# Two-layer GraphSAGE mixture of experts with normalised input and top-two gating

A Trainium2 kernel in raw Bass, and a series of changes to it. Each change is traced through the code, then its result is given.

The kernel normalises 1250 rows in ten row tiles, computes top-two softmax gates, and turns the edge list into a count matrix `C` by one-hot matmuls. A fast path adds 64 edge groups into moving windows of `C`, and a slow path chosen at run time builds 27 fixed windows of 48 columns and keeps a remainder in `C_rest`. The tensor engine then runs two graph layers per expert with operands split into high and low fp16 parts, through four `ring` PSUM slots, two `ps_z` and two `ps_a`. The scalar and vector engines evacuate PSUM, rescale weights and add the gated result into `acc`. Beyond the program order of each queue, the order between and within engines comes from hand-written semaphores, six of which start with one `CREDIT`.

## The inputs

The reference program's inputs, by name, type and shape:

~~~text
x: float32 [1250, 512]
src: int32 [40000]
dst: int32 [40000]
L0_gnn_gate_W: float32 [512, 4]
L0_gnn_gate_b: float32 [4]
L0_gnn_Wl: float32 [4, 2, 512, 512]
L0_gnn_bl: float32 [4, 2, 512]
L0_gnn_Wr: float32 [4, 2, 512, 512]
~~~

## The kernel

This version passes the check below.

~~~python
from contextlib import ExitStack
import concourse.bass as bass
from concourse import mybir
ALU = mybir.AluOpType
ACT = mybir.ActivationFunctionType
AX = mybir.AxisListType
F32 = mybir.dt.float32
F16 = mybir.dt.float16
F8 = mybir.dt.float8e4
I32 = mybir.dt.int32
U8 = mybir.dt.uint8
P = 128
WIN = 48
CREDIT = 1
SLOTS = 4
HSCALE = 1024.0
YSCALE = 2.0 ** -24
EXP1 = 1 << 23
TINY = 2.0 ** -60
def sage_moe_kernel(nc, x, src, dst, gate_W, gate_b, Wl, bl, Wr, out):
    N, D = x.shape
    E, L = Wl.shape[0], Wl.shape[1]
    NE = src.shape[0]
    FC = D // P
    NT = (N + P - 1) // P
    ROWS = [min(P, N - t * P) for t in range(NT)]
    TAIL = ROWS[-1]
    CH = 5
    EP = 125
    EG = CH * EP
    G = NE // EG
    assert G * EG == NE and G == 64 and G % SLOTS == 0
    AW = NT * WIN
    assert AW <= 512
    NWIN = (N + WIN - 1) // WIN
    CW = 1300
    assert CW >= N - 1 + WIN and CW >= NWIN * WIN
    NC = [(0, 417), (417, 417), (834, 416)]
    NCW = 417
    L0 = FC * len(NC)
    RING = L0 + NT
    assert RING - SLOTS >= L0 and L0 % 2 == 0 and NT % 2 == 0
    with ExitStack() as ctx:
        def sb(name, shape, dt):
            return ctx.enter_context(nc.sbuf_tensor(name, shape, dt))
        def psum(name, shape, dt=F32):
            return ctx.enter_context(nc.psum_tensor(name, shape, dt))
        def sem(name):
            return ctx.enter_context(nc.semaphore(name))
        ring = [psum(f"ring{i}", [P, 512]) for i in range(SLOTS)]
        ps_z = [psum(f"ps_z{i}", [P, 512]) for i in range(2)]
        ps_a = [psum(f"ps_a{i}", [P, 512]) for i in range(2)]
        C = sb("C", [P, NT * CW], F16)
        C_rest = sb("C_rest", [P, NT * CW], F8)
        hT = sb("hT", [P, 2, FC, N], F16)
        aT = sb("aT", [P, 2, FC, N], F16)
        h1T = sb("h1T", [P, 2, FC, N], F16)
        W16 = sb("W16", [P, L, 2, 2, FC, D], F16)
        W32 = sb("W32", [P, 2, FC * D], F32)
        acc = sb("acc", [P, NT, D], F32)
        y = sb("y", [P, 2, NT, D], F16)
        tmp32 = sb("tmp32", [P, 2, NCW], F32)
        inv_bc = sb("inv_bc", [P, N], F32)
        bias1 = sb("bias1", [P, D], F32)
        zt = sb("zt", [P, 3, D], F32)
        ident = sb("ident", [P, P], F32)
        ones16 = sb("ones16", [P, P], F16)
        iota_i = zt.ap().rearrange("p a d -> p (a d)")[:, 0:AW].bitcast(I32)
        iota16 = sb("iota16", [P, AW], F16)
        minmax = sb("minmax", [G, 2], F32)
        dst_c, shi_c, slo_c = (inv_bc[0:EP, k * CH * G:(k + 1) * CH * G].rearrange("p (c g) -> p c g", c=CH)
                               for k in range(3))
        col_c = sb("col_c", [EP, CH, G], F32)
        row = sb("row", [P, 2, G], F32)
        base_i = sb("base_i", [1, G], I32)
        chk = sb("chk", [1, 3, G], F32)
        chk3 = sb("chk3", [1, 8], F32)
        flag_i = sb("flag_i", [1, 1], I32)
        stats = sb("stats", [P, NT, 6], F32)
        mv = sb("mv", [P, NT, 2], F32)
        rs = sb("rs", [P, 4, NT], F32)
        gW = sb("gW", [P, FC, E], F32)
        gb = sb("gb", [P, E], F32)
        logit = sb("logit", [P, NT, E], F32)
        wins = sb("wins", [P, NT, E], F32)
        beat = sb("beat", [P, 2, NT], F32)
        gmax = sb("gmax", [P, NT, 1], F32)
        gsum = sb("gsum", [P, NT, 1], F32)
        gate = sb("gate", [P, E, NT], F32)
        gate_now = sb("gate_now", [P, NT], F32)
        inv_col = sb("inv_col", [P, NT], F32)
        inv_s = sb("inv_s", [P, NT], F32)
        b_rows = sb("b_rows", [E * FC, P], F32)
        b0T = sb("b0T", [P, E * FC], F32)
        bmax = sb("bmax", [P, E], F32)
        bmaxA = sb("bmaxA", [P, E], F32)
        bs = sb("bs", [P, FC], F32)
        wmax = sb("wmax", [P, 1], F32)
        wmaxA = sb("wmaxA", [P, 1], F32)
        sc = sb("sc", [P, 12], F32)
        done_mark = sb("done_mark", [1, 8], F32)
        hotA = aT.ap().rearrange("p a c n -> p (a c n)")[0:EP, 0:SLOTS * CH * AW].rearrange(
            "p (u c a) -> p u c a", u=SLOTS, c=CH)
        hotB = W16.ap()[:, 1].rearrange("p a b c d -> p (a b c d)")[0:EP, 0:SLOTS * CH * P].rearrange(
            "p (u c b) -> p u c b", u=SLOTS, c=CH)
        w32_flat = W32.ap().rearrange("p a b -> p (a b)")
        def edge_tmp(k):
            return w32_flat[0:G, k * EG:(k + 1) * EG]
        dst_i, src_i, dst_f, shi_f, slo_f = (edge_tmp(k) for k in range(5))
        shi_i = edge_tmp(5)
        mm_bc = w32_flat[0:G, 6 * EG:6 * EG + 2 * EP].rearrange("p (k e) -> p k e", k=2)
        hT32 = h1T.ap().rearrange("p a c n -> p (a c n)").bitcast(F32).rearrange("p (c n) -> p c n", c=FC)
        h32 = zt
        near16 = zt.ap()[:, 1, 0:AW // 2].bitcast(F16).rearrange("p (t n) -> p t n", n=WIN)
        rest8 = zt.ap()[:, 2, 0:AW // 4].bitcast(F8).rearrange("p (t n) -> p t n", n=WIN)
        C3 = C.ap().rearrange("p (t n) -> p t n", t=NT)
        R3 = C_rest.ap().rearrange("p (t n) -> p t n", t=NT)
        names = ("dst_in src_in consts_in w_in b1_in out_done edges_split edges_T win_ready"
                 " ident_ready iota_ready iotas_cast C_zero ones_ready flag_ready dve"
                 " bn_done sqrt_done h1_scale_ready xn_ready h32_ready h16hi_ready h16lo_ready hT_ps hT32_ready hThi_ready hTlo_ready"
                 " gates_ps b0_ps b0_ready exp_done gates_done"
                 " hot_ready counted added slow_hot slow_counted slow_read slow_evac C_ready"
                 " deg_ps inv_ready invcol_ps invcol_ready"
                 " ring_full agg0_scaled agg0_hi agg0_lo"
                 " wmax_ready wmax_all scale_ready Whi_ready Wlo_ready"
                 " l0_read l0_lo y_hi y_lo z_full a_full z_read t_ready relu_ready tile_done bmax_ready bmax_all").split()
        S = {n: sem(n) for n in names}
        x_in = [sem(f"x_in{j}") for j in range(NT // 2)]
        x_rows = x.rearrange("(o n) d -> o n d", o=1)
        Wl_q = Wl.rearrange("e l (c p) d -> (e l) p c d", p=P)
        Wr_q = Wr.rearrange("e l (c p) d -> (e l) p c d", p=P)
        W32v = W32.ap().rearrange("p a (c d) -> p a c d", c=FC)
        QN = E * L
        block = ctx.enter_context(nc.Block())
        @block.sync
        def _(sp):
            sp.dma_start(dst_i.bitcast(I32), dst.rearrange("(g e) -> g e", e=EG)).then_inc(S["dst_in"], 16)
            sp.dma_start(src_i.bitcast(I32), src.rearrange("(g e) -> g e", e=EG)).then_inc(S["src_in"], 16)
            for j in range(NT // 2):
                t = 2 * j
                if ROWS[t + 1] == P:
                    sp.dma_start(acc[:, t:t + 2, :], x[t * P:(t + 2) * P, :].rearrange("(a p) d -> p a d", p=P)
                                 ).then_inc(x_in[j], 16)
                else:
                    sp.dma_start(acc[:, t, :], x[t * P:(t + 1) * P, :]).then_inc(x_in[j], 16)
                    sp.dma_start(acc[0:TAIL, t + 1, :], x[(t + 1) * P:N, :]).then_inc(x_in[j], 16)
            sp.dma_start(gW[:], gate_W.rearrange("(c p) e -> p c e", p=P)).then_inc(S["consts_in"], 16)
            sp.dma_start(gb[:], gate_b.partition_broadcast(P)).then_inc(S["consts_in"], 16)
            for e in range(E):
                sp.dma_start(b_rows[e * FC:(e + 1) * FC, :], bl[e, 0, :].rearrange("(c p) -> c p", p=P)
                             ).then_inc(S["consts_in"], 16)
            sp.wait_ge(S["edges_T"], 1)
            sp.dma_start(W32v[:, 0], Wl_q[0]).then_inc(S["w_in"], 16)
            sp.dma_start(W32v[:, 1], Wr_q[0]).then_inc(S["w_in"], 16)
            def expert_loads(e, last):
                sp.wait_ge(S["Whi_ready"], e * 2 + 1)
                sp.wait_ge(S["Wlo_ready"], e * 2 + 1)
                sp.dma_start(W32v[:, 0], Wl_q[bass.ds(e * 2 + 1, 1)].rearrange("o p c d -> p (o c) d")
                             ).then_inc(S["w_in"], 16)
                sp.dma_start(W32v[:, 1], Wr_q[bass.ds(e * 2 + 1, 1)].rearrange("o p c d -> p (o c) d")
                             ).then_inc(S["w_in"], 16)
                sp.wait_ge(S["z_read"], CREDIT + e * NT)
                sp.dma_start(bias1[:], bl[bass.ds(e, 1), 1, :].rearrange("a d -> (a d)").partition_broadcast(P)
                             ).then_inc(S["b1_in"], 16)
                sp.wait_ge(S["Whi_ready"], e * 2 + 2)
                sp.wait_ge(S["Wlo_ready"], e * 2 + 2)
                if not last:
                    sp.dma_start(W32v[:, 0], Wl_q[bass.ds(e * 2 + 2, 1)].rearrange("o p c d -> p (o c) d")
                                 ).then_inc(S["w_in"], 16)
                    sp.dma_start(W32v[:, 1], Wr_q[bass.ds(e * 2 + 2, 1)].rearrange("o p c d -> p (o c) d")
                                 ).then_inc(S["w_in"], 16)
            with sp.Fori(0, E - 1) as e:
                expert_loads(e, False)
            expert_loads(E - 1, True)
            for t in range(NT):
                sp.wait_ge(S["tile_done"], CREDIT + (E - 1) * NT + t + 1)
                sp.dma_start(out[t * P:t * P + ROWS[t], :], acc[0:ROWS[t], t, :]).then_inc(S["out_done"], 16)
            sp.wait_ge(S["out_done"], 16 * NT)
        @block.gpsimd
        def _(pool):
            nc.gpsimd.memset(ident[:], 0.0).then_inc(S["ident_ready"], 1)
            pool.wait_ge(S["ident_ready"], 1)
            nc.gpsimd.affine_select(out=ident[:], in_=ident[:], compare_op=ALU.not_equal, fill=1.0, base=0,
                                    pattern=[[-1, P]], channel_multiplier=1).then_inc(S["ident_ready"], 1)
            nc.gpsimd.iota(iota_i, pattern=[[1, AW]], base=0, channel_multiplier=0).then_inc(S["iota_ready"], 1)
            nc.gpsimd.memset(C.ap().bitcast(F32), 0.0).then_inc(S["C_zero"], 1)
            pool.wait_ge(S["bmax_ready"], 1)
            nc.gpsimd.partition_all_reduce(bmaxA[:], bmax[:], P, bass.bass_isa.ReduceOp.max
                                           ).then_inc(S["bmax_all"], 1)
            for q in range(QN):
                pool.wait_ge(S["wmax_ready"], q + 1)
                nc.gpsimd.partition_all_reduce(wmaxA[:], wmax[:], P, bass.bass_isa.ReduceOp.max
                                               ).then_inc(S["wmax_all"], 1)
        @block.scalar
        def _(act):
            act.wait_ge(S["bn_done"], 1)
            nc.scalar.activation(rs[:, 1, :], rs[:, 0, :], ACT.Sqrt).then_inc(S["sqrt_done"], 1)
            for t in range(NT):
                r = ROWS[t]
                act.wait_ge(S["xn_ready"], t + 1)
                if t >= 2:
                    act.wait_ge(S["h16lo_ready"], t - 1)
                    act.wait_ge(S["hT_ps"], t - 1)
                nc.scalar.activation(h32[0:r, t % 2, :], h32[0:r, t % 2, :], ACT.Relu).then_inc(S["h32_ready"], 1)
                act.wait_ge(S["h32_ready"], t + 1)
                nc.scalar.activation(y[0:r, 0, t, :], h32[0:r, t % 2, :], ACT.Copy, scale=HSCALE
                                     ).then_inc(S["h16hi_ready"], 1)
                act.wait_ge(S["hT_ps"], t + 1)
                pv = ps_z[t % 2][:, :].rearrange("p (c n) -> p c n", c=FC)[:, :, 0:r]
                nc.scalar.activation(hT32[:, :, t * P:t * P + r], pv, ACT.Copy).then_inc(S["hT32_ready"], 1)
                nc.scalar.activation(hT[:, 0, :, t * P:t * P + r], pv, ACT.Copy, scale=HSCALE
                                     ).then_inc(S["hThi_ready"], 1)
            act.wait_ge(S["gates_done"], 1)
            nc.scalar.activation(logit[:], logit[:], ACT.Exp).then_inc(S["exp_done"], 1)
            def split_hi(q, l):
                act.wait_ge(S["scale_ready"], q + 1)
                nc.scalar.activation(W16[:, l, 0, :, :, :].rearrange("p a c d -> p (a c d)"), w32_flat,
                                     ACT.Copy, scale=sc[:, 3 * l:3 * l + 1]).then_inc(S["Whi_ready"], 1)
            for i in range(L0):
                c, (n0, w) = i // len(NC), NC[i % len(NC)]
                if i == 1:
                    split_hi(0, 0)
                act.wait_ge(S["agg0_scaled"], i + 1)
                nc.scalar.activation(aT[:, 0, c, n0:n0 + w], tmp32[:, i % 2, 0:w], ACT.Copy
                                     ).then_inc(S["agg0_hi"], 1)
            def expert(e, last):
                for i in range(L0):
                    c, (n0, w) = i // len(NC), NC[i % len(NC)]
                    act.wait_ge(S["ring_full"], L0 + e * RING + i + 1)
                    if i == 0:
                        act.wait_ge(S["l0_lo"], e * L0 + L0)
                    elif i >= 2:
                        act.wait_ge(S["l0_lo"], e * L0 + L0 + i - 1)
                    if i == 0:
                        act.wait_ge(S["h1_scale_ready"], e + 1)
                        act.wait_ge(S["t_ready"], CREDIT + e * NT)
                    nc.scalar.activation(tmp32[:, i % 2, 0:w], ring[i % SLOTS][:, 0:w], ACT.Relu,
                                         bias=bs[:, c:c + 1], scale=sc[:, 6:7])
                    nc.scalar.activation(h1T[:, 0, c, n0:n0 + w], ring[i % SLOTS][:, 0:w], ACT.Relu,
                                         bias=bs[:, c:c + 1], scale=sc[:, 6:7]).then_inc(S["l0_read"], 1)
                    if i == 2:
                        split_hi(e * 2 + 1, 1)
                for t in range(NT):
                    i, r = L0 + t, ROWS[t]
                    act.wait_ge(S["ring_full"], L0 + e * RING + i + 1)
                    nc.scalar.activation(y[0:r, 0, t, :], ring[i % SLOTS][0:r, :], ACT.Copy, scale=YSCALE
                                         ).then_inc(S["y_hi"], 1)
                for t in range(NT):
                    r = ROWS[t]
                    act.wait_ge(S["t_ready"], CREDIT + e * NT + t + 1)
                    nc.scalar.activation(zt[0:r, t % 3, :], zt[0:r, t % 3, :], ACT.Relu,
                                         scale=gate_now[0:r, t:t + 1]).then_inc(S["relu_ready"], 1)
                    if t == 2 and not last:
                        split_hi(e * 2 + 2, 0)
            with act.Fori(0, E - 1) as e:
                expert(e, False)
            expert(E - 1, True)
        def slow_columns(dve, V, w):
            def then(ins, k):
                ins.then_inc(S["slow_evac"], 1)
                dve.wait_ge(S["slow_evac"], w * 6 + k)
            inside = zt[0:EP, 0, 0:CH * G].rearrange("p (c g) -> p c g", c=CH)
            below = zt[0:EP, 1, 0:CH * G].rearrange("p (c g) -> p c g", c=CH)
            V.tensor_scalar(below, dst_c, float(WIN), None, ALU.is_lt)
            then(V.tensor_scalar(inside, dst_c, 0.0, None, ALU.is_ge), 1)
            V.tensor_tensor(inside, inside, below, ALU.mult)
            then(V.scalar_tensor_tensor(out=col_c[:], in0=shi_c, scalar=float(WIN), in1=dst_c,
                                        op0=ALU.mult, op1=ALU.add), 2)
            V.scalar_tensor_tensor(out=col_c[:], in0=col_c[:], scalar=1.0, in1=inside,
                                   op0=ALU.add, op1=ALU.mult)
            then(V.tensor_scalar(dst_c, dst_c, -float(WIN), None, ALU.add), 3)
            then(V.tensor_scalar(col_c[:], col_c[:], -1.0, None, ALU.add), 4)
        @block.vector
        def _(dve):
            chain = [0]
            def link(ins):
                chain[0] += 1
                ins.then_inc(S["dve"], 1)
                dve.wait_ge(S["dve"], chain[0])
            V = nc.vector
            for k, n in enumerate(("y_lo", "t_ready", "tile_done", "z_read", "slow_read", "added")):
                V.memset(done_mark[:, k + 2:k + 3], 0.0).then_inc(S[n], CREDIT)
            V.memset(ones16[:], 1.0)
            V.memset(mv[:], 1.0)
            V.memset(logit[:], 0.0)
            V.memset(inv_col[:], 0.0).then_inc(S["ones_ready"], 1)
            dve.wait_ge(S["iota_ready"], 1)
            V.tensor_copy(iota16[:], iota_i).then_inc(S["iotas_cast"], 1)
            dve.wait_ge(S["dst_in"], 16)
            link(V.tensor_copy(dst_f, dst_i.bitcast(I32)))
            V.tensor_reduce(minmax[:, 0:1], dst_f, AX.X, ALU.min)
            link(V.tensor_reduce(minmax[:, 1:2], dst_f, AX.X, ALU.max))
            dve.wait_ge(S["src_in"], 16)
            link(V.tensor_scalar(shi_i.bitcast(I32), src_i.bitcast(I32), 7, None, ALU.logical_shift_right))
            link(V.tensor_copy(shi_f, shi_i.bitcast(I32)))
            link(V.tensor_scalar(shi_i.bitcast(I32), src_i.bitcast(I32), P - 1, None, ALU.bitwise_and))
            link(V.memset(mm_bc, 0.0))
            V.tensor_scalar(mm_bc[:, 0, :], mm_bc[:, 0, :], minmax[:, 0:1], None, ALU.add)
            V.tensor_scalar(mm_bc[:, 1, :], mm_bc[:, 1, :], minmax[:, 1:2], None, ALU.add)
            V.tensor_copy(slo_f, shi_i.bitcast(I32)).then_inc(S["edges_split"], 1)
            dve.wait_ge(S["edges_T"], 1)
            pc = [ring[k][0:EP, 0:CH * G].rearrange("p (c g) -> p c g", c=CH) for k in range(3)]
            V.tensor_copy(row[0:EP, 0, :], ring[3][0:EP, 0:G])
            V.tensor_copy(row[0:EP, 1, :], ring[3][0:EP, G:2 * G])
            V.tensor_copy(dst_c, pc[0])
            V.tensor_copy(shi_c, pc[1])
            link(V.tensor_copy(slo_c, pc[2]))
            V.tensor_copy(base_i[:], row[0:1, 0, :])
            link(V.scalar_tensor_tensor(out=col_c[:], in0=shi_c, scalar=float(WIN), in1=dst_c,
                                        op0=ALU.mult, op1=ALU.add))
            V.tensor_tensor(col_c[:], col_c[:], row[0:EP, 0:1, :].to_broadcast([EP, CH, G]), ALU.subtract)
            mn, mx = row[0:1, 0, :], row[0:1, 1, :]
            V.tensor_tensor(chk[:, 0, :], mx, mn, ALU.subtract)
            V.tensor_tensor(chk[:, 1, 0:G - 1], mx[:, 0:G - 1], mn[:, 1:G], ALU.subtract)
            link(V.tensor_tensor(chk[:, 2, 0:G - 3], mx[:, 0:G - 3], mn[:, 3:G], ALU.subtract))
            V.tensor_reduce(chk3[:, 0:1], chk[:, 0, :], AX.X, ALU.max)
            V.tensor_reduce(chk3[:, 1:2], chk[:, 1, 0:G - 1], AX.X, ALU.max)
            link(V.tensor_reduce(chk3[:, 2:3], chk[:, 2, 0:G - 3], AX.X, ALU.max))
            V.tensor_scalar(chk3[:, 3:4], chk3[:, 0:1], float(WIN), None, ALU.is_ge)
            V.tensor_scalar(chk3[:, 4:5], chk3[:, 1:2], 0.0, None, ALU.is_gt)
            link(V.tensor_scalar(chk3[:, 5:6], chk3[:, 2:3], 0.0, None, ALU.is_ge))
            link(V.tensor_reduce(chk3[:, 6:7], chk3[:, 3:6], AX.X, ALU.max))
            V.tensor_copy(flag_i[:], chk3[:, 6:7]).then_inc(S["flag_ready"], 1)
            for t in range(NT):
                r = ROWS[t]
                if t % 2 == 0:
                    dve.wait_ge(x_in[t // 2], 16 if ROWS[t + 1] == P else 32)
                ins = V.bn_stats(stats[0:r, t, :], acc[0:r, t, :])
            link(ins)
            for t in range(NT):
                r = ROWS[t]
                ins = V.bn_aggr(mv[0:r, t, :], stats[0:r, t, :])
            link(ins)
            V.tensor_scalar(rs[:, 0, :], mv[:, :, 1], 1e-5, None, ALU.add).then_inc(S["bn_done"], 1)
            dve.wait_ge(S["sqrt_done"], 1)
            link(V.reciprocal(rs[:, 2, :], rs[:, 1, :]))
            link(V.tensor_tensor(rs[:, 3, :], rs[:, 2, :], rs[:, 2, :], ALU.mult))
            link(V.tensor_tensor(rs[:, 3, :], rs[:, 3, :], rs[:, 0, :], ALU.mult))
            link(V.tensor_scalar(rs[:, 3, :], rs[:, 3, :], -0.5, 1.5, ALU.mult, ALU.add))
            link(V.tensor_tensor(rs[:, 2, :], rs[:, 2, :], rs[:, 3, :], ALU.mult))
            def normalize(t):
                r = ROWS[t]
                if t >= 2:
                    dve.wait_ge(S["hT_ps"], t - 1)
                    dve.wait_ge(S["h16lo_ready"], t - 1)
                    dve.wait_ge(S["h16hi_ready"], t - 1)
                V.tensor_scalar(h32[0:r, t % 2, :], acc[0:r, t, :], mv[0:r, t, 0:1], rs[0:r, 2, t:t + 1],
                                ALU.subtract, ALU.mult).then_inc(S["xn_ready"], 1)
            def low_parts(t):
                r = ROWS[t]
                dve.wait_ge(S["h16hi_ready"], t + 1)
                V.scalar_tensor_tensor(out=y[0:r, 1, t, :], in0=h32[0:r, t % 2, :], scalar=HSCALE,
                                       in1=y[0:r, 0, t, :], op0=ALU.mult, op1=ALU.subtract
                                       ).then_inc(S["h16lo_ready"], 1)
                dve.wait_ge(S["hThi_ready"], t + 1)
                V.scalar_tensor_tensor(out=hT[:, 1, :, t * P:t * P + r], in0=hT32[:, :, t * P:t * P + r],
                                       scalar=HSCALE, in1=hT[:, 0, :, t * P:t * P + r],
                                       op0=ALU.mult, op1=ALU.subtract).then_inc(S["hTlo_ready"], 1)
            normalize(0)
            normalize(1)
            for t in range(NT):
                low_parts(t)
                if t + 2 < NT:
                    normalize(t + 2)
            dve.wait_ge(S["b0_ps"], 1)
            link(V.tensor_copy(b0T[:], ps_a[1][:, 0:E * FC]))
            V.tensor_reduce(bmax[:], b0T[:].rearrange("p (e c) -> p e c", c=FC), AX.X, ALU.max,
                            apply_absolute_value=True).then_inc(S["bmax_ready"], 1)
            dve.wait_ge(S["gates_ps"], 1)
            pg = ps_a[0][:, 0:NT * E].rearrange("p (t e) -> p t e", e=E)
            V.tensor_copy(logit[:, 0:NT - 1, :], pg[:, 0:NT - 1, :])
            link(V.tensor_copy(logit[0:TAIL, NT - 1, :], pg[0:TAIL, NT - 1, :]))
            link(V.tensor_tensor(logit[:], logit[:], gb[:].rearrange("p (o e) -> p o e", o=1
                                                                     ).to_broadcast([P, NT, E]), ALU.add))
            link(V.memset(wins[:], 0.0))
            for i in range(E):
                for j in range(i + 1, E):
                    link(V.tensor_tensor(beat[:, 0, :], logit[:, :, i], logit[:, :, j], ALU.is_ge))
                    V.tensor_tensor(wins[:, :, i], wins[:, :, i], beat[:, 0, :], ALU.add)
                    link(V.tensor_scalar(beat[:, 1, :], beat[:, 0, :], -1.0, 1.0, ALU.mult, ALU.add))
                    link(V.tensor_tensor(wins[:, :, j], wins[:, :, j], beat[:, 1, :], ALU.add))
            link(V.tensor_reduce(gmax[:, :, 0], logit[:], AX.X, ALU.max))
            V.tensor_tensor(logit[:], logit[:], gmax[:].to_broadcast([P, NT, E]), ALU.subtract
                            ).then_inc(S["gates_done"], 1)
            link(V.tensor_scalar(wins[:], wins[:], float(E - 2), None, ALU.is_ge))
            dve.wait_ge(S["exp_done"], 1)
            link(V.tensor_reduce(gsum[:, :, 0], logit[:], AX.X, ALU.add))
            link(V.reciprocal(gsum[:], gsum[:]))
            link(V.tensor_tensor(logit[:], logit[:], gsum[:].to_broadcast([P, NT, E]), ALU.mult))
            link(V.tensor_tensor(gate[:].rearrange("p e t -> p t e"), logit[:], wins[:], ALU.mult))
            dve.wait_ge(S["C_zero"], 1)
            need_slow = dve.value_load(flag_i[:], min_val=0, max_val=1)
            def one_hots(u, gi, cols):
                for c in range(CH):
                    V.tensor_scalar(hotA[:, u, c, :], iota16[0:EP, :], cols[:, c, bass.ds(gi, 1)], None,
                                    ALU.is_equal)
                    ins = V.tensor_scalar(hotB[:, u, c, :], iota16[0:EP, 0:P], slo_c[:, c, bass.ds(gi, 1)],
                                          None, ALU.is_equal)
                return ins
            def add_counts(u, gi, b):
                dve.wait_ge(S["counted"], gi + 1)
                dve.wait_ge(S["added"], CREDIT + gi)
                dest = C3[:, :, bass.ds(b, WIN)]
                V.tensor_tensor(dest, ring[u][:, 0:AW].rearrange("p (t n) -> p t n", n=WIN), dest, ALU.add
                                ).then_inc(S["added"], 1)
            def load_base(gi):
                return dve.value_load(base_i[0:1, bass.ds(gi, 1)], min_val=0, max_val=N - 1)
            with dve.If(need_slow == 0):
                one_hots(0, 0, col_c).then_inc(S["hot_ready"], 1)
                with dve.Fori(0, G // SLOTS - 1) as i:
                    for u in range(SLOTS):
                        one_hots((u + 1) % SLOTS, i * SLOTS + u + 1, col_c).then_inc(S["hot_ready"], 1)
                        add_counts(u, i * SLOTS + u, load_base(i * SLOTS + u))
                for u in range(SLOTS):
                    g = G - SLOTS + u
                    if u + 1 < SLOTS:
                        one_hots(u + 1, g + 1, col_c).then_inc(S["hot_ready"], 1)
                    add_counts(u, g, load_base(g))
                dve.wait_ge(S["added"], CREDIT + G)
            with dve.Else():
                with dve.Fori(0, NWIN) as w:
                    slow_columns(dve, V, w)
                    V.memset(done_mark[:, 1:2], 0.0)
                    with dve.Fori(0, G) as g:
                        one_hots(0, g, col_c).then_inc(S["slow_hot"], 1)
                        dve.wait_ge(S["slow_counted"], w * G + g + 1)
                    pw = ring[0][:, 0:AW].rearrange("p (t n) -> p t n", n=WIN)
                    V.tensor_copy(near16, pw).then_inc(S["slow_evac"], 1)
                    dve.wait_ge(S["slow_evac"], w * 6 + 5)
                    V.tensor_copy(C3[:, :, bass.ds(w * WIN, WIN)], near16)
                    V.tensor_tensor(rest8, pw, near16, ALU.subtract, saturate=False).then_inc(S["slow_evac"], 1)
                    dve.wait_ge(S["slow_evac"], w * 6 + 6)
                    V.tensor_copy(R3[:, :, bass.ds(w * WIN, WIN)].bitcast(U8), rest8.bitcast(U8)
                                  ).then_inc(S["slow_read"], 1)
                dve.wait_ge(S["slow_read"], CREDIT + NWIN)
            V.memset(done_mark[:, 0:1], 0.0).then_inc(S["C_ready"], 1)
            dve.wait_ge(S["deg_ps"], 1)
            for k, (n0, w) in enumerate(NC):
                link(V.tensor_scalar(inv_bc[:, n0:n0 + w], ring[k][:, 0:w], 1.0, None, ALU.max))
                link(V.reciprocal(inv_bc[:, n0:n0 + w], inv_bc[:, n0:n0 + w]))
                ins = V.scalar_tensor_tensor(out=inv_bc[:, n0:n0 + w], in0=ring[k][:, 0:w], scalar=0.0,
                                             in1=inv_bc[:, n0:n0 + w], op0=ALU.is_gt, op1=ALU.mult)
            ins.then_inc(S["inv_ready"], 1)
            dve.wait_ge(S["inv_ready"], 1)
            def w_max(q):
                dve.wait_ge(S["w_in"], (q + 1) * 32)
                V.tensor_reduce(wmax[:], w32_flat, AX.X, ALU.max, apply_absolute_value=True
                                ).then_inc(S["wmax_ready"], 1)
                dve.wait_ge(S["wmax_all"], q + 1)
            sci = sc.ap().bitcast(I32)
            SC_OPS = [0]
            def scales(q, e, layer, steps):
                s0 = 3 * layer
                def then(ins):
                    steps(ins)
                then(V.tensor_scalar(sc[:, s0 + 2:s0 + 3], wmaxA[:], TINY, None, ALU.max))
                then(V.tensor_scalar(sci[:, s0 + 1:s0 + 2], sci[:, s0 + 2:s0 + 3], 0x7F800000, None,
                                     ALU.bitwise_and))
                then(V.tensor_scalar(sci[:, s0:s0 + 1], sci[:, s0 + 1:s0 + 2], -1.0, float(268 * EXP1),
                                     ALU.mult, ALU.add))
                then(V.tensor_scalar(sci[:, s0 + 1:s0 + 2], sci[:, s0 + 1:s0 + 2], float(-14 * EXP1), None,
                                     ALU.add))
                if layer == 0:
                    then(V.scalar_tensor_tensor(out=sc[:, 9:10], in0=sc[:, 2:3], scalar=2.0 * D,
                                                in1=bmaxA[:, bass.ds(e, 1)], op0=ALU.mult, op1=ALU.add))
                    then(V.tensor_scalar(sci[:, 8:9], sci[:, 9:10], 0x7F800000, None, ALU.bitwise_and))
                    then(V.tensor_scalar(sci[:, 7:8], sci[:, 8:9], -1.0, float(268 * EXP1), ALU.mult, ALU.add))
                    then(V.tensor_scalar(sci[:, 8:9], sci[:, 8:9], float(-14 * EXP1), None, ALU.add))
                    then(V.scalar_tensor_tensor(out=sc[:, 10:11], in0=sc[:, 1:2], scalar=1.0 / HSCALE,
                                                in1=sc[:, 7:8], op0=ALU.mult, op1=ALU.mult))
            def w_low(layer):
                return V.scalar_tensor_tensor(
                    out=W16[:, layer, 1, :, :, :].rearrange("p a c d -> p (a c d)"), in0=w32_flat,
                    scalar=sc[:, 3 * layer:3 * layer + 1],
                    in1=W16[:, layer, 0, :, :, :].rearrange("p a c d -> p (a c d)"),
                    op0=ALU.mult, op1=ALU.subtract)
            dve.wait_ge(S["bmax_all"], 1)
            dve.wait_ge(S["consts_in"], 16 * (2 + E))
            w_max(0)
            scales(0, 0, 0, link)
            V.memset(done_mark[:, 0:1], 0.0).then_inc(S["scale_ready"], 1)
            dve.wait_ge(S["invcol_ps"], 1)
            V.tensor_copy(inv_col[:, 0:NT - 1], ps_a[0][:, 0:NT - 1])
            V.tensor_copy(inv_col[0:TAIL, NT - 1:NT], ps_a[0][0:TAIL, NT - 1:NT]).then_inc(S["invcol_ready"], 1)
            def agg0_low(i):
                c, (n0, w) = i // len(NC), NC[i % len(NC)]
                dve.wait_ge(S["agg0_hi"], i + 1)
                V.tensor_tensor(aT[:, 1, c, n0:n0 + w], tmp32[:, i % 2, 0:w], aT[:, 0, c, n0:n0 + w],
                                ALU.subtract).then_inc(S["agg0_lo"], 1)
            for i in range(L0):
                c, (n0, w) = i // len(NC), NC[i % len(NC)]
                dve.wait_ge(S["ring_full"], i + 1)
                if i >= 2:
                    dve.wait_ge(S["agg0_lo"], i - 1)
                V.tensor_tensor(tmp32[:, i % 2, 0:w], ring[i % SLOTS][:, 0:w], inv_bc[:, n0:n0 + w], ALU.mult
                                ).then_inc(S["agg0_scaled"], 1)
                if i >= 1:
                    agg0_low(i - 1)
                if i == 2:
                    dve.wait_ge(S["Whi_ready"], 1)
                    w_low(0).then_inc(S["Wlo_ready"], 1)
            agg0_low(L0 - 1)
            V.memset(done_mark[:, 0:1], 0.0).then_inc(S["l0_lo"], L0)
            base = chain[0]
            PER = 1 + 4 + 1 + 9
            def expert(e, last):
                cnt = [0]
                def step(ins):
                    cnt[0] += 1
                    ins.then_inc(S["dve"], 1)
                    dve.wait_ge(S["dve"], e * PER + base + cnt[0])
                V.tensor_copy(gate_now[:], gate[:, bass.ds(e, 1), :].rearrange("p o t -> p (o t)"))
                V.tensor_copy(sc[:, 11:12], sc[:, 8:9])
                V.tensor_copy(sc[:, 6:7], sc[:, 10:11])
                step(V.tensor_scalar(bs[:], b0T[:, bass.ds(e * FC, FC)], sc[:, 7:8], None, ALU.mult))
                V.memset(done_mark[:, 0:1], 0.0).then_inc(S["h1_scale_ready"], 1)
                for i in range(L0):
                    c, (n0, w) = i // len(NC), NC[i % len(NC)]
                    dve.wait_ge(S["l0_read"], e * L0 + i + 1)
                    V.tensor_tensor(h1T[:, 1, c, n0:n0 + w], tmp32[:, i % 2, 0:w], h1T[:, 0, c, n0:n0 + w],
                                    ALU.subtract).then_inc(S["l0_lo"], 1)
                    if i == 0:
                        w_max(e * 2 + 1)
                        scales(e * 2 + 1, e, 1, step)
                        step(V.tensor_tensor(sc[:, 5:6], sc[:, 4:5], sc[:, 11:12], ALU.mult))
                        V.tensor_scalar(inv_s[:], inv_col[:], sc[:, 5:6], 1.0 / YSCALE, ALU.mult, ALU.mult)
                        V.memset(done_mark[:, 0:1], 0.0).then_inc(S["scale_ready"], 1)
                    if i == 3:
                        dve.wait_ge(S["Whi_ready"], e * 2 + 2)
                        w_low(1).then_inc(S["Wlo_ready"], 1)
                for t in range(NT):
                    i, r = L0 + t, ROWS[t]
                    dve.wait_ge(S["y_hi"], e * NT + t + 1)
                    V.scalar_tensor_tensor(out=y[0:r, 1, t, :], in0=ring[i % SLOTS][0:r, :], scalar=YSCALE,
                                           in1=y[0:r, 0, t, :], op0=ALU.mult, op1=ALU.subtract
                                           ).then_inc(S["y_lo"], 1)
                dve.wait_ge(S["b1_in"], 16 * e + 16)
                def add_tile(t):
                    r = ROWS[t]
                    dve.wait_ge(S["relu_ready"], e * NT + t + 1)
                    V.tensor_tensor(acc[0:r, t, :], acc[0:r, t, :], zt[0:r, t % 3, :], ALU.add
                                    ).then_inc(S["tile_done"], 1)
                for t in range(NT):
                    r = ROWS[t]
                    dve.wait_ge(S["z_full"], e * NT + t + 1)
                    dve.wait_ge(S["tile_done"], CREDIT + e * NT + max(t - 2, 0))
                    V.scalar_tensor_tensor(out=zt[0:r, t % 3, :], in0=ps_z[t % 2][0:r, :],
                                           scalar=sc[0:r, 5:6], in1=bias1[0:r, :], op0=ALU.mult, op1=ALU.add
                                           ).then_inc(S["z_read"], 1)
                    dve.wait_ge(S["z_read"], CREDIT + e * NT + t + 1)
                    dve.wait_ge(S["a_full"], e * NT + t + 1)
                    V.scalar_tensor_tensor(out=zt[0:r, t % 3, :], in0=ps_a[t % 2][0:r, :],
                                           scalar=inv_s[0:r, t:t + 1], in1=zt[0:r, t % 3, :],
                                           op0=ALU.mult, op1=ALU.add).then_inc(S["t_ready"], 1)
                    if t >= 1:
                        add_tile(t - 1)
                    if t == 1 and not last:
                        w_max(e * 2 + 2)
                        scales(e * 2 + 2, e + 1, 0, step)
                        V.memset(done_mark[:, 0:1], 0.0).then_inc(S["scale_ready"], 1)
                    if t == 4 and not last:
                        dve.wait_ge(S["Whi_ready"], e * 2 + 3)
                        w_low(0).then_inc(S["Wlo_ready"], 1)
                add_tile(NT - 1)
                assert last or cnt[0] == PER
            with dve.Fori(0, E - 1) as e:
                expert(e, False)
            expert(E - 1, True)
        @block.tensor
        def _(pe):
            T = nc.tensor
            pe.wait_ge(S["ident_ready"], 2)
            pe.wait_ge(S["edges_split"], 1)
            for k, v in enumerate((dst_f, shi_f, slo_f)):
                for c in range(CH):
                    T.transpose(ring[k][0:EP, c * G:(c + 1) * G], v[:, c * EP:(c + 1) * EP], ident[0:G, 0:G])
            T.transpose(ring[3][0:EP, 0:G], mm_bc[:, 0, :], ident[0:G, 0:G])
            T.transpose(ring[3][0:EP, G:2 * G], mm_bc[:, 1, :], ident[0:G, 0:G]).then_inc(S["edges_T"], 1)
            pe.wait_ge(S["consts_in"], 16 * (2 + E))
            T.transpose(ps_a[1][:, 0:E * FC], b_rows[:], ident[0:E * FC, 0:E * FC]).then_inc(S["b0_ps"], 1)
            def gates(t):
                r = ROWS[t]
                pe.wait_ge(S["hT32_ready"], t + 1)
                for c in range(FC):
                    mm = T.matmul(ps_a[0][0:r, t * E:(t + 1) * E], hT32[:, c, t * P:t * P + r], gW[:, c, :],
                                  start=(c == 0), stop=(c == FC - 1))
                return mm
            for t in range(NT):
                r = ROWS[t]
                pe.wait_ge(S["h32_ready"], t + 1)
                if t >= 2:
                    pe.wait_ge(S["hThi_ready"], t - 1)
                for c in range(FC):
                    mm = T.transpose(ps_z[t % 2][:, c * P:c * P + r], h32[0:r, t % 2, c * P:(c + 1) * P],
                                     ident[0:r, 0:r])
                mm.then_inc(S["hT_ps"], 1)
                if t >= 1:
                    gates(t - 1)
            gates(NT - 1).then_inc(S["gates_ps"], 1)
            pe.wait_ge(S["flag_ready"], 1)
            need_slow = pe.value_load(flag_i[:], min_val=0, max_val=1)
            def count(u, start, stop):
                for c in range(CH):
                    mm = T.matmul(ring[u][:, 0:AW], hotB[:, u, c, :], hotA[:, u, c, :],
                                  start=(start and c == 0), stop=(stop and c == CH - 1))
                return mm
            with pe.If(need_slow == 0):
                for g in range(SLOTS):
                    pe.wait_ge(S["hot_ready"], g + 1)
                    count(g, True, True).then_inc(S["counted"], 1)
                with pe.Fori(1, G // SLOTS) as i:
                    for u in range(SLOTS):
                        pe.wait_ge(S["hot_ready"], i * SLOTS + u + 1)
                        pe.wait_ge(S["added"], CREDIT + i * SLOTS + u - (SLOTS - 1))
                        count(u, True, True).then_inc(S["counted"], 1)
            with pe.Else():
                with pe.Fori(0, NWIN) as w:
                    pe.wait_ge(S["slow_read"], CREDIT + w)
                    pe.wait_ge(S["slow_hot"], w * G + 1)
                    count(0, True, False).then_inc(S["slow_counted"], 1)
                    with pe.Fori(1, G - 1) as g:
                        pe.wait_ge(S["slow_hot"], w * G + g + 1)
                        count(0, False, False).then_inc(S["slow_counted"], 1)
                    pe.wait_ge(S["slow_hot"], (w + 1) * G)
                    count(0, False, True).then_inc(S["slow_counted"], 1)
            pe.wait_ge(S["C_ready"], 1)
            pe.wait_ge(S["ones_ready"], 1)
            for k, (n0, w) in enumerate(NC):
                T.matmul(ring[k][:, 0:w], ones16[:], C3[:, 0, n0:n0 + w], start=True, stop=False)
                with pe.If(need_slow != 0):
                    for t in range(NT):
                        T.matmul(ring[k][:, 0:w], ones16[0:ROWS[t], :], R3[0:ROWS[t], t, n0:n0 + w],
                                 start=False, stop=False)
                for t in range(1, NT):
                    mm = T.matmul(ring[k][:, 0:w], ones16[0:ROWS[t], :], C3[0:ROWS[t], t, n0:n0 + w],
                                  start=False, stop=(t == NT - 1))
            mm.then_inc(S["deg_ps"], 1)
            pe.wait_ge(S["inv_ready"], 1)
            for t in range(NT):
                mm = T.matmul(ps_a[0][0:ROWS[t], t:t + 1], inv_bc[0:1, t * P:t * P + ROWS[t]], ident[0:1, 0:1],
                              start=True, stop=True)
            mm.then_inc(S["invcol_ps"], 1)
            pe.wait_ge(S["h16lo_ready"], NT)
            for i in range(L0):
                c, (n0, w) = i // len(NC), NC[i % len(NC)]
                if i >= SLOTS:
                    pe.wait_ge(S["agg0_scaled"], i - SLOTS + 1)
                def part(k, t, M3, start, stop):
                    r = ROWS[t]
                    return T.matmul(ring[i % SLOTS][:, 0:w], y[0:r, k, t, c * P:(c + 1) * P],
                                    M3[0:r, t, n0:n0 + w], start=start, stop=stop)
                part(0, 0, C3, True, False)
                with pe.If(need_slow != 0):
                    for t in range(NT):
                        part(0, t, R3, False, False)
                        part(1, t, R3, False, False)
                part(1, 0, C3, False, False)
                for t in range(1, NT):
                    part(0, t, C3, False, False)
                    mm = part(1, t, C3, False, t == NT - 1)
                mm.then_inc(S["ring_full"], 1)
            PAIRS = ((0, 0), (0, 1), (1, 0))
            def expert(e, last):
                pe.wait_ge(S["Wlo_ready"], e * 2 + 1)
                pe.wait_ge(S["hTlo_ready"], NT)
                pe.wait_ge(S["y_lo"], CREDIT + e * NT)
                pe.wait_ge(S["agg0_lo"], L0)
                for i in range(L0):
                    c, (n0, w) = i // len(NC), NC[i % len(NC)]
                    if i >= SLOTS:
                        pe.wait_ge(S["l0_read"], e * L0 + i - SLOTS + 1)
                    n = 0
                    for m, X in ((1, hT), (0, aT)):
                        for k in range(FC):
                            for a, b in PAIRS:
                                mm = T.matmul(ring[i % SLOTS][:, 0:w], W16[:, 0, a, m, k, c * P:(c + 1) * P],
                                              X[:, b, k, n0:n0 + w], start=(n == 0), stop=(n == 6 * FC - 1))
                                n += 1
                    mm.then_inc(S["ring_full"], 1)
                pe.wait_ge(S["Wlo_ready"], e * 2 + 2)
                for t in range(NT):
                    i, r = L0 + t, ROWS[t]
                    if t == 0:
                        pe.wait_ge(S["l0_lo"], e * L0 + 2 * L0)
                    if t < SLOTS:
                        pe.wait_ge(S["l0_read"], e * L0 + i - SLOTS + 1)
                    else:
                        pe.wait_ge(S["y_lo"], CREDIT + e * NT + t - SLOTS + 1)
                    n = 0
                    for k in range(FC):
                        for a, b in PAIRS:
                            mm = T.matmul(ring[i % SLOTS][0:r, :], h1T[:, b, k, t * P:t * P + r],
                                          W16[:, 1, a, 0, k, :], start=(n == 0), stop=(n == 3 * FC - 1))
                            n += 1
                    mm.then_inc(S["ring_full"], 1)
                for t in range(NT):
                    r = ROWS[t]
                    if t < 2:
                        pe.wait_ge(S["t_ready"], CREDIT + e * NT)
                    else:
                        pe.wait_ge(S["z_read"], CREDIT + e * NT + t - 1)
                    n = 0
                    for k in range(FC):
                        for a, b in PAIRS:
                            mm = T.matmul(ps_z[t % 2][0:r, :], h1T[:, b, k, t * P:t * P + r],
                                          W16[:, 1, a, 1, k, :], start=(n == 0), stop=(n == 3 * FC - 1))
                            n += 1
                    mm.then_inc(S["z_full"], 1)
                    if t == 0:
                        pe.wait_ge(S["y_lo"], CREDIT + (e + 1) * NT)
                    if t >= 2:
                        pe.wait_ge(S["t_ready"], CREDIT + e * NT + t - 1)
                    def part(k, s, M3, start, stop):
                        q = ROWS[s]
                        return T.matmul(ps_a[t % 2][0:r, :], M3[0:q, s, t * P:t * P + r], y[0:q, k, s, :],
                                        start=start, stop=stop)
                    part(0, 0, C3, True, False)
                    with pe.If(need_slow != 0):
                        for s in range(NT):
                            part(0, s, R3, False, False)
                            part(1, s, R3, False, False)
                    part(1, 0, C3, False, False)
                    for s in range(1, NT):
                        part(0, s, C3, False, False)
                        mm = part(1, s, C3, False, s == NT - 1)
                    mm.then_inc(S["a_full"], 1)
            with pe.Fori(0, E - 1) as e:
                expert(e, False)
            expert(E - 1, True)
_INS = ["x", "src", "dst", "L0_gnn_gate_W", "L0_gnn_gate_b", "L0_gnn_Wl", "L0_gnn_bl", "L0_gnn_Wr"]
_OUTS = [((1250, 512), "float32")]
def kernel(**inputs):
    import numpy as _np
    import concourse.bacc as _bacc
    from concourse import mybir as _mybir
    from concourse.bass_utils import run_bass_kernel_spmd as _run
    nc = _bacc.Bacc("TRN2", target_bir_lowering=False, num_devices=1)
    arrays, args = {}, []
    for name in _INS:
        a = _np.ascontiguousarray(inputs[name])
        arrays[f"in_{name}_dram"] = a
        args.append(nc.dram_tensor(f"in_{name}_dram", a.shape, _mybir.dt.from_np(a.dtype), kind="ExternalInput").ap())
    for i, (shape, dtype) in enumerate(_OUTS):
        dt = _mybir.dt.from_np(_np.dtype(dtype))
        args.append(nc.dram_tensor(f"out_{i}_dram", shape, dt, kind="ExternalOutput").ap())
    sage_moe_kernel(nc, *args)
    r = _run(nc, [arrays], core_ids=[0])
    return r.results[0]["out_0_dram"]
~~~

## The check

Each version is built for the chip and then run in the instruction-level simulator with its race detector on. The run must end, and the outputs must be finite and agree with the reference within bounds. A version can fail by a data race (a PSUM bank conflict among them), a semaphore race, a deadlock, NaN or inf, wrong values, a read of memory that it has not written, or a refusal by the build. The simulator fills memory that was never written with NaN and refuses most reads of bytes that still belong to an earlier tile.

## Change 1, to the kernel above

~~~diff
--- before.py
+++ after.py
@@ -432,7 +432,7 @@
                     dve.wait_ge(S["slow_evac"], w * 6 + 6)
                     V.tensor_copy(R3[:, :, bass.ds(w * WIN, WIN)].bitcast(U8), rest8.bitcast(U8)
                                   ).then_inc(S["slow_read"], 1)
-                dve.wait_ge(S["slow_read"], CREDIT + NWIN)
+                dve.wait_ge(S["slow_read"], NWIN)
             V.memset(done_mark[:, 0:1], 0.0).then_inc(S["C_ready"], 1)
             dve.wait_ge(S["deg_ps"], 1)
             for k, (n0, w) in enumerate(NC):
@@ -543,7 +543,7 @@
                 for t in range(NT):
                     r = ROWS[t]
                     dve.wait_ge(S["z_full"], e * NT + t + 1)
-                    dve.wait_ge(S["tile_done"], CREDIT + e * NT + max(t - 2, 0))
+                    dve.wait_ge(S["tile_done"], e * NT + max(t - 2, 0))
                     V.scalar_tensor_tensor(out=zt[0:r, t % 3, :], in0=ps_z[t % 2][0:r, :],
                                            scalar=sc[0:r, 5:6], in1=bias1[0:r, :], op0=ALU.mult, op1=ALU.add
                                            ).then_inc(S["z_read"], 1)
~~~

The change drops `CREDIT` from two vector-engine waits, the `slow_read` wait that ends the slow counting path and the `tile_done` wait that precedes each write of `zt[0:r, t % 3, :]`. Two things are to be checked: whether the last window's copy into `R3` is complete before `C_ready` is signalled, and whether `add_tile(t - 3)` has finished reading its `zt` slot before that slot is rewritten.

When all 27 slow windows are done `slow_read` stands at 28, one from the credit and 27 from the copies into `R3`. The wait for `NWIN` passes at 27, so it leaves the last copy uncovered. The next vector instruction is the memset that increments `C_ready`. The Trainium skill, page "PSUM — Partial Sum Buffer", calls the vector queue strict FIFO and says that an increment attached to an engine instruction fires on completion. `C_ready` therefore rises behind that copy, and the tensor engine reads `R3` only after `pe.wait_ge(S["C_ready"], 1)`.

`add_tile(t - 3)` waits for its Relu through `relu_ready` and is issued in step t-2. Step t-1 then issues its first `zt` write and waits with `dve.wait_ge(S["z_read"], CREDIT + e * NT + t + 1)`, at its own `t`, for that write to complete. The write is queued behind `add_tile(t - 3)`, so the slot is free before step t. For t below 3 in a later expert, the `dve` wait after `bs` already covers the previous expert's adds.

Verdict: it passes the check.

Result: the version passed the check.

## Change 2, to the kernel above

~~~diff
--- before.py
+++ after.py
@@ -615,7 +615,7 @@
                         count(u, True, True).then_inc(S["counted"], 1)
             with pe.Else():
                 with pe.Fori(0, NWIN) as w:
-                    pe.wait_ge(S["slow_read"], CREDIT + w)
+                    pe.wait_ge(S["slow_read"], w)
                     pe.wait_ge(S["slow_hot"], w * G + 1)
                     count(0, True, False).then_inc(S["slow_counted"], 1)
                     with pe.Fori(1, G - 1) as g:
@@ -663,7 +663,7 @@
             def expert(e, last):
                 pe.wait_ge(S["Wlo_ready"], e * 2 + 1)
                 pe.wait_ge(S["hTlo_ready"], NT)
-                pe.wait_ge(S["y_lo"], CREDIT + e * NT)
+                pe.wait_ge(S["y_lo"], e * NT)
                 pe.wait_ge(S["agg0_lo"], L0)
                 for i in range(L0):
                     c, (n0, w) = i // len(NC), NC[i % len(NC)]
~~~

The change drops `CREDIT` from two tensor-engine waits, the `slow_read` wait that opens each slow window and the `y_lo` wait that opens each call of `expert`. Two things are to be checked: whether the vector engine has finished reading `ring[0]` before the next window's first `count` overwrites it, and whether the previous expert's `y_lo` reads of `ring` are complete before the next layer-0 matmuls overwrite those slots.

In window w-1 the vector engine reads `ring[0]` twice, in the copy to `near16` and in the subtraction into `rest8`. It waits for both through `slow_evac`, at the sixth count of that window, before it issues the copy into `R3`. Window w's `one_hots` come later on the same queue. The tensor engine's next line is `pe.wait_ge(S["slow_hot"], w * G + 1)`, which needs the first of those `one_hots` complete. Both reads of `ring[0]` have therefore ended before `count(0, True, False)` overwrites it, whatever `slow_read` holds.

Ten `y_lo` increments belong to each expert, on top of the one credit. The weakened wait at the top of expert e can pass with the previous expert's tenth still open. That expert's own body, however, holds `pe.wait_ge(S["y_lo"], CREDIT + (e + 1) * NT)` at its t == 0 aggregation, which with its index e-1 demands `CREDIT + e * NT`. The tensor engine has passed it already. At e = 0 no expert has read `ring`, and `pe.wait_ge(S["agg0_lo"], L0)` covers the twelve aggregation reads.

Verdict: it passes the check.

Result: the version passed the check.

## Change 3, to the kernel above

~~~diff
--- before.py
+++ after.py
@@ -98,7 +98,7 @@
         wmax = sb("wmax", [P, 1], F32)
         wmaxA = sb("wmaxA", [P, 1], F32)
         sc = sb("sc", [P, 12], F32)
-        done_mark = sb("done_mark", [1, 8], F32)
+        done_mark = sb("done_mark", [1, 2], F32)
         hotA = aT.ap().rearrange("p a c n -> p (a c n)")[0:EP, 0:SLOTS * CH * AW].rearrange(
             "p (u c a) -> p u c a", u=SLOTS, c=CH)
         hotB = W16.ap()[:, 1].rearrange("p a b c d -> p (a b c d)")[0:EP, 0:SLOTS * CH * P].rearrange(
@@ -278,8 +278,8 @@
                 ins.then_inc(S["dve"], 1)
                 dve.wait_ge(S["dve"], chain[0])
             V = nc.vector
-            for k, n in enumerate(("y_lo", "t_ready", "tile_done", "z_read", "slow_read", "added")):
-                V.memset(done_mark[:, k + 2:k + 3], 0.0).then_inc(S[n], CREDIT)
+            for n in ("y_lo", "t_ready", "tile_done", "z_read", "slow_read", "added"):
+                V.memset(done_mark[:, 0:1], 0.0).then_inc(S[n], CREDIT)
             V.memset(ones16[:], 1.0)
             V.memset(mv[:], 1.0)
             V.memset(logit[:], 0.0)
~~~

The change shrinks `done_mark` from eight columns to two and makes the six memsets that grant the starting `CREDIT` all write `done_mark[:, 0:1]`. Two things are to be checked: whether every remaining access to `done_mark` stays within two columns, and whether successive vector-engine memsets of the same element may follow one another with no wait between them.

Besides the six credit memsets, the code writes `done_mark[:, 0:1]`, in the memsets that raise `C_ready`, `scale_ready`, `l0_lo` and `h1_scale_ready`, and `done_mark[:, 1:2]` in each slow window. No line reads the buffer. Columns 0 and 1 both exist in a `[1, 2]` tensor, so every access stays inside it.

The six credit memsets now store to one element. The memset for `y_lo` goes first and the one for `t_ready` directly follows. They increment different semaphores, and the loop contains no `dve.wait_ge` on either. The Trainium skill, page "VectorE: DVE Perf Modes", describes the DRAIN between vector ops as a start-to-start gap and not a data-visibility fence. The kernel's own `link` puts a wait between dependent vector instructions.

No wait orders the second write of `done_mark` after the first, so the `t_ready` memset races with the `y_lo` memset. All six store 0.0 and nobody reads it, so a chip would be unharmed; the check's ordering rule alone is broken.

Verdict: it fails with a data race.

Result: the version failed with a data race.

~~~text
RaceCondition: Single-core race (core 0)
WRITE(done_mark) without proper synchronization with prior op WRITE(done_mark) which is DVE instruction #1, but this WRITE is only synchronized with DVE instructions through #0.
Prior Instruction I-579 : DVE Memset out=[dt.float32@done_mark_set:[[2, 1], [1, 1]]] mode=Const constant=0  update:S[y_lo]++1
Current Instruction I-580 : DVE Memset out=[dt.float32@done_mark_set:[[2, 1], [1, 1]]] mode=Const constant=0  update:S[t_ready]++1
~~~

## Change 4, to the kernel above

~~~diff
--- before.py
+++ after.py
@@ -416,14 +416,15 @@
                     if u + 1 < SLOTS:
                         one_hots(u + 1, g + 1, col_c).then_inc(S["hot_ready"], 1)
                     add_counts(u, g, load_base(g))
-                dve.wait_ge(S["added"], CREDIT + G)
+                dve.wait_ge(S["added"], G)
             with dve.Else():
                 with dve.Fori(0, NWIN) as w:
                     slow_columns(dve, V, w)
                     V.memset(done_mark[:, 1:2], 0.0)
                     with dve.Fori(0, G) as g:
+                        dve.wait_ge(S["slow_counted"], w * G + g)
                         one_hots(0, g, col_c).then_inc(S["slow_hot"], 1)
-                        dve.wait_ge(S["slow_counted"], w * G + g + 1)
+                    dve.wait_ge(S["slow_counted"], (w + 1) * G)
                     pw = ring[0][:, 0:AW].rearrange("p (t n) -> p t n", n=WIN)
                     V.tensor_copy(near16, pw).then_inc(S["slow_evac"], 1)
                     dve.wait_ge(S["slow_evac"], w * 6 + 5)
~~~

The change drops `CREDIT` from the `added` wait that ends the fast path, and moves the slow path's `slow_counted` wait ahead of `one_hots`, with a further wait after the loop. Two things are to be checked: whether the last `add_counts` write to `C` is complete before `C_ready` is signalled, and whether `hotA`, `hotB` and `ring[0]` are each touched only after the matmuls using them have completed.

`added` starts at 1 and the 64 calls of `add_counts` bring it to 65. The wait for `G` passes at 64, with the last addition to `C` possibly still open. The next vector instruction is the memset that increments `C_ready`. The vector queue is strict FIFO and the increment fires on the memset's completion, so the last addition is through by then. The tensor engine reads `C3` only after `C_ready`, and no later vector instruction touches `C`.

Before `one_hots(0, g, col_c)` the wait is `w * G + g`. The g-th count of a window increments `slow_counted` on its fifth matmul, and matmuls complete in program order, so the previous count has finished with slot 0 of `hotA` and `hotB`. The tensor engine still waits for `slow_hot` before each count.

Its window gives 1 + 62 + 1 = 64 increments, so `(w + 1) * G` is reached only after the last count, and `near16` reads a finished `ring[0]`. At g = 0 the value `w * G` was already seen when the previous window closed, and it is 0 in the first, so no circle forms.

Verdict: it passes the check.

Result: the version passed the check.

## Change 5, on top of change 1

~~~diff
--- before.py
+++ after.py
@@ -490,8 +490,6 @@
             for i in range(L0):
                 c, (n0, w) = i // len(NC), NC[i % len(NC)]
                 dve.wait_ge(S["ring_full"], i + 1)
-                if i >= 2:
-                    dve.wait_ge(S["agg0_lo"], i - 1)
                 V.tensor_tensor(tmp32[:, i % 2, 0:w], ring[i % SLOTS][:, 0:w], inv_bc[:, n0:n0 + w], ALU.mult
                                 ).then_inc(S["agg0_scaled"], 1)
                 if i >= 1:
@@ -543,7 +541,6 @@
                 for t in range(NT):
                     r = ROWS[t]
                     dve.wait_ge(S["z_full"], e * NT + t + 1)
-                    dve.wait_ge(S["tile_done"], e * NT + max(t - 2, 0))
                     V.scalar_tensor_tensor(out=zt[0:r, t % 3, :], in0=ps_z[t % 2][0:r, :],
                                            scalar=sc[0:r, 5:6], in1=bias1[0:r, :], op0=ALU.mult, op1=ALU.add
                                            ).then_inc(S["z_read"], 1)
~~~

The change removes the vector engine's `agg0_lo` wait before each write of `tmp32` from i = 2 on and its `tile_done` wait before each write of `zt`. Two things are to be checked: whether both the scalar engine and `agg0_low(i - 2)` have finished with `tmp32[:, i % 2, 0:w]` before it is rewritten, and whether the Relu and `add_tile(t - 3)` have finished with `zt[0:r, t % 3, :]` before it is rewritten.

`tmp32` has two slots. At i = 1 the vector engine writes slot 1 and then issues `agg0_low(0)`, which reads slot 0. At i = 2 its next instruction is the multiply that rewrites slot 0. The scalar engine is done with slot 0, because `agg0_low(0)` itself waits for `agg0_hi` at 1. The multiply waits only for `ring_full` at 3, and the tensor engine raises that with no wait on `agg0_lo`: below i = `SLOTS` it has no wait on the vector engine inside this loop.

So nothing says that `agg0_low(0)` has completed. The Trainium skill, page "VectorE: DVE Perf Modes", calls the DRAIN between vector ops a start-to-start gap and not a data-visibility fence, so queue position does not stand for it.

For `zt`, `add_tile(t - 3)` follows its Relu through `relu_ready` and is issued in step t-2. Step t-1's first write is queued behind it, and the kept `z_read` wait sees that write complete. This place holds. The i = 2 write of `tmp32` races with the read in `agg0_low(0)`.

Verdict: it fails with a data race.

Result: the version failed with a data race.

~~~text
RaceCondition: Single-core race (core 0)
WRITE(tmp32) without proper synchronization with prior op READ(tmp32) which is DVE instruction #863, but this WRITE is only synchronized with DVE instructions through #861.
Prior Instruction I-1478 : DVE TensorTensor wait:S[agg0_hi]>=1 out=[dt.float16@aT_set+5000:[[10000, 128], [1, 417]]] in=[dt.float32@tmp32_set:[[834, 128], [1, 417]], dt.float16@aT_set:[[10000, 128], [1, 417]]] op=AluOpType.subtract  update:S[agg0_lo]++1
Current Instruction I-1480 : DVE TensorTensor wait:S[ring_full]>=3 out=[dt.float32@tmp32_set:[[834, 128], [1, 416]]] in=[dt.float32@ring2_set:[[512, 128], [1, 416]], dt.float32@inv_bc_set+834:[[1250, 128], [1, 416]]] op=AluOpType.mult  update:S[agg0_scaled]++1
~~~

## Change 6, to the kernel above

~~~diff
--- before.py
+++ after.py
@@ -342,7 +342,6 @@
                 r = ROWS[t]
                 if t >= 2:
                     dve.wait_ge(S["hT_ps"], t - 1)
-                    dve.wait_ge(S["h16lo_ready"], t - 1)
                     dve.wait_ge(S["h16hi_ready"], t - 1)
                 V.tensor_scalar(h32[0:r, t % 2, :], acc[0:r, t, :], mv[0:r, t, 0:1], rs[0:r, 2, t:t + 1],
                                 ALU.subtract, ALU.mult).then_inc(S["xn_ready"], 1)
@@ -399,7 +398,7 @@
                 return ins
             def add_counts(u, gi, b):
                 dve.wait_ge(S["counted"], gi + 1)
-                dve.wait_ge(S["added"], CREDIT + gi)
+                dve.wait_ge(S["added"], gi)
                 dest = C3[:, :, bass.ds(b, WIN)]
                 V.tensor_tensor(dest, ring[u][:, 0:AW].rearrange("p (t n) -> p t n", n=WIN), dest, ALU.add
                                 ).then_inc(S["added"], 1)
@@ -547,7 +546,7 @@
                     V.scalar_tensor_tensor(out=zt[0:r, t % 3, :], in0=ps_z[t % 2][0:r, :],
                                            scalar=sc[0:r, 5:6], in1=bias1[0:r, :], op0=ALU.mult, op1=ALU.add
                                            ).then_inc(S["z_read"], 1)
-                    dve.wait_ge(S["z_read"], CREDIT + e * NT + t + 1)
+                    dve.wait_ge(S["z_read"], e * NT + t + 1)
                     dve.wait_ge(S["a_full"], e * NT + t + 1)
                     V.scalar_tensor_tensor(out=zt[0:r, t % 3, :], in0=ps_a[t % 2][0:r, :],
                                            scalar=inv_s[0:r, t:t + 1], in1=zt[0:r, t % 3, :],
@@ -611,7 +610,7 @@
                 with pe.Fori(1, G // SLOTS) as i:
                     for u in range(SLOTS):
                         pe.wait_ge(S["hot_ready"], i * SLOTS + u + 1)
-                        pe.wait_ge(S["added"], CREDIT + i * SLOTS + u - (SLOTS - 1))
+                        pe.wait_ge(S["added"], i * SLOTS + u - (SLOTS - 1))
                         count(u, True, True).then_inc(S["counted"], 1)
             with pe.Else():
                 with pe.Fori(0, NWIN) as w:
@@ -685,7 +684,7 @@
                     if t < SLOTS:
                         pe.wait_ge(S["l0_read"], e * L0 + i - SLOTS + 1)
                     else:
-                        pe.wait_ge(S["y_lo"], CREDIT + e * NT + t - SLOTS + 1)
+                        pe.wait_ge(S["y_lo"], e * NT + t - SLOTS + 1)
                     n = 0
                     for k in range(FC):
                         for a, b in PAIRS:
@@ -696,9 +695,9 @@
                 for t in range(NT):
                     r = ROWS[t]
                     if t < 2:
-                        pe.wait_ge(S["t_ready"], CREDIT + e * NT)
+                        pe.wait_ge(S["t_ready"], e * NT)
                     else:
-                        pe.wait_ge(S["z_read"], CREDIT + e * NT + t - 1)
+                        pe.wait_ge(S["z_read"], e * NT + t - 1)
                     n = 0
                     for k in range(FC):
                         for a, b in PAIRS:
@@ -707,9 +706,9 @@
                             n += 1
                     mm.then_inc(S["z_full"], 1)
                     if t == 0:
-                        pe.wait_ge(S["y_lo"], CREDIT + (e + 1) * NT)
+                        pe.wait_ge(S["y_lo"], (e + 1) * NT)
                     if t >= 2:
-                        pe.wait_ge(S["t_ready"], CREDIT + e * NT + t - 1)
+                        pe.wait_ge(S["t_ready"], e * NT + t - 1)
                     def part(k, s, M3, start, stop):
                         q = ROWS[s]
                         return T.matmul(ps_a[t % 2][0:r, :], M3[0:q, s, t * P:t * P + r], y[0:q, k, s, :],
~~~

The change removes the `h16lo_ready` wait from `normalize` and drops `CREDIT` from several vector- and tensor-engine waits on `added`, `z_read`, `y_lo` and `t_ready`. Two things are to be checked: whether `add_counts` and the second write of `zt` read only completed results of earlier vector instructions, and whether the vector engine has finished with `ring`, `ps_z`, `ps_a` and `y` before the tensor engine uses them.

`added` carries one credit, so a wait for `gi` covers additions up to gi-2. `counted` covers `one_hots` gi, which is issued before addition gi-1, so overlapping windows of `C` can be read early. The `z_read` wait at `e * NT + t + 1` is met by tile t-1, leaving tile t's first `zt` write open when the second reads it.

At e = 0, t = 4 the tensor engine's `y_lo` wait is for 1, which the credit alone meets, so `ring[0]` can be overwritten before the vector engine reads it for tile 0's low part.

These faults lie in counting and the experts. `normalize` runs earlier. `h32` is `zt`, used in two slots. `low_parts(0)` reads slot 0 in the instruction that raises `h16lo_ready`, and `normalize(2)` rewrites slot 0. Its remaining waits, `hT_ps` and `h16hi_ready` at 1, come from the tensor and scalar engines, whose tile 0 work never waits for `h16lo_ready`; nor does `hThi_ready`. The write of `zt` in `normalize(2)` is unordered against that read, and this race comes first.

Verdict: it fails with a data race.

Result: the version failed with a data race.

~~~text
RaceCondition: Single-core race (core 0)
WRITE(zt) without proper synchronization with prior op READ(zt) which is DVE instruction #69, but this WRITE is only synchronized with DVE instructions through #67.
Prior Instruction I-677 : DVE TensorScalarPtr wait:S[h16hi_ready]>=1 out=[dt.float16@y_set+5120:[[10240, 128], [1, 512]]] in=[dt.float32@zt_set:[[1536, 128], [1, 512]], 1024, dt.float16@y_set:[[10240, 128], [1, 512]]] op0=AluOpType.mult reverse0=False op1=AluOpType.subtract reverse1=False apply_transpose=False is_tensor_scalar_addr=False is_scalar_tensor_tensor=True is_tensor_tensor_scan=False negate_second_output=False  update:S[h16lo_ready]++1
[cut]
~~~
